# A change to a kernel

A Trainium2 kernel in raw Bass. Each change is traced through the code before it is run; then its result is given, and at the end why.

## The inputs

From the reference program:

~~~python
kernel_name = 'mk_seq_preln_d1_jaxref_r4_6f2c23'
~~~

The reference program's inputs, by name, type and shape:

~~~text
L0_attn_x: float32 [2, 2048, 256]
L0_attn_Wq: float32 [256, 256]
L0_attn_bq: float32 [256]
L0_attn_Wk: float32 [256, 256]
L0_attn_bk: float32 [256]
L0_attn_Wv: float32 [256, 256]
L0_attn_bv: float32 [256]
L0_attn_Wo: float32 [256, 256]
L0_attn_bo: float32 [256]
L0_ffn_gate_w: float32 [8, 256]
L0_ffn_up_w: float32 [8, 256, 256]
L0_ffn_up_b: float32 [8, 256]
L0_ffn_down_w: float32 [8, 256, 256]
L0_ffn_down_b: float32 [8, 256]
L0_ffn_sh_up_w: float32 [256, 256]
L0_ffn_sh_up_b: float32 [256]
L0_ffn_sh_down_w: float32 [256, 256]
L0_ffn_sh_down_b: float32 [256]
~~~

## The kernel

This version passes the check below. Parts that the changes do not touch are left out, as marked.

~~~python
from contextlib import ExitStack
import concourse.bass as bass
from concourse import mybir
P = 128
ALU = mybir.AluOpType
ACT = mybir.ActivationFunctionType
AX_X = mybir.AxisListType.X
F32 = mybir.dt.float32
F32R = mybir.dt.float32r
B, T, D = 2, 2048, 256
H, DH = 16, 16
NE = 8
HID = 256
TOK = 512
CH = TOK // P
NT = B * T // TOK
TPB = T // TOK
KC = D // P
HG = 4
NG = H // HG
HH = H // KC
SLOT = 32
VW = DH + 1
EPS_LN = 1e-5
EPS_DEN = 1e-6
GAP = [
    [("CORE", 0)],
    [("CORE", 1), ("U", 0)],
    [("CORE", 2), ("T", 0)],
    [("CORE", 3), ("U", 1), ("OT", 0)],
# ... lines 31 to 46 stand in the diff
]
GAPS = len(GAP)
FRONT = ("LN1", "Q", "K", "EXP", "MAP", "V", "KT")
# ... lines 50 to 56 stand in the diff
    for products in GAP:
        for name, k in products:
            if name in NO_BANK:
                continue
            for product in ([("A", 2 * k), ("A", 2 * k + 1)] if name == "CORE" else [(name, k)]):
                last = k % 2 if product in FRONT_ORDER else 1 - last
                bank_of[product] = last
                place[product] = count[last]
                count[last] += 1
    return bank_of, place, count
# ... lines 67 to 75 stand in the diff
def build(nc, x, w_att, w_up, w_down, w_gate, b_qk, b_vo, b_up, b_down, ident_in, causal_in, select_in, rank_in, out):
    with ExitStack() as ctx:
        def sb(name, shape, dtype=F32):
            return ctx.enter_context(nc.sbuf_tensor(name, shape, dtype))
        def sem(name):
            return ctx.enter_context(nc.semaphore(name))
        att_hi = [sb(f"w{m}_hi", [P, KC, D], F32R) for m in ATT_MATS]
        att_lo = [sb(f"w{m}_lo", [P, KC, D], F32R) for m in ATT_MATS]
        up_hi = sb("up_hi", [P, NE + 1, KC, HID], F32R)
        up_lo = sb("up_lo", [P, NE + 1, KC, HID], F32R)
        down_hi = sb("down_hi", [P, NE + 1, KC, D], F32R)
        down_lo = sb("down_lo", [P, NE + 1, KC, D], F32R)
        gate_hi = sb("gate_hi", [P, KC, P], F32R)
        gate_lo = sb("gate_lo", [P, KC, P], F32R)
        bdown_hi = sb("bdown_hi", [P, D], F32R)
        bdown_lo = sb("bdown_lo", [P, D], F32R)
        select = sb("select_r", [P, NE], F32R)
        stage = [sb(f"stage{i}", [P, KC * D]) for i in range(NUM_STAGE)]
        ident = sb("ident_sb", [P, P])
        causal = sb("causal_sb", [P, P])
        rank = sb("rank_sb", [P, CH, NE])
        select_f = sb("select_f", [P, NE])
        bqk = sb("bqk", [P, 2 * KC])
        bqk_minus = sb("bqk_minus", [P, 2 * KC])
        bvo = sb("bvo", [P, 2, D])
        bup = sb("bup", [P, (NE + 1) * KC])
        minus_half = sb("minus_half", [P, CH])
        x_in = sb("x_in", [P, 2, CH, D])
        x2 = sb("x2", [P, 2, CH, D])
        xn_q = sb("xn_q", [P, CH * D])
        xn = xn_q[:, :].rearrange("p (c d) -> p c d", c=CH)
        q_map = xn_q[:, :].rearrange("p (k n) -> p k n", k=KC)
        xT_hi = sb("xT_hi", [P, KC, TOK], F32R)
        xT_lo = sb("xT_lo", [P, KC, TOK], F32R)
        q_diag = sb("q_diag", [P, 2, H, P])
        k_map = sb("k_map", [P, KC, TOK])[:, :, :]
        k_tok = sb("k_tok", [P, CH, D])
        v_slot = sb("v_slot", [P, CH, H, SLOT])
        work = sb("work", [P, 2, TOK])
        above = {"Q": k_tok[:, :, :].rearrange("p (k j) d -> p k (j d)", k=KC), "K": work[:, :, :]}
# ... lines 116 to 128 left out
        var1, var = sb("var1", [P, CH]), sb("var", [P, CH])
        rstd1, rstd = sb("rstd1", [P, CH]), sb("rstd", [P, CH])
# ... lines 131 to 140 left out
        h_hi = sb("h_hi", [P, KC, TOK], F32R)
        h_lo = sb("h_lo", [P, KC, TOK], F32R)
        ab = [ctx.enter_context(nc.psum_tensor(f"ab{i}", [P, TOK], F32)) for i in range(2)]
        ob = ctx.enter_context(nc.psum_tensor("ob", [P, TOK], F32))
# ... lines 145 to 154 stand in the diff
        small_lo = sem("small_lo")
        x_loaded = sem("x_loaded")
        ln1_stats, ln1_mean, ln1_var = sem("ln1_stats"), sem("ln1_mean"), sem("ln1_var")
        ln1_rstd, xn_ready, x_biased = sem("ln1_rstd"), sem("xn_ready"), sem("x_biased")
        ab_full = [sem(f"ab_full{i}") for i in range(2)]
        ab_free = [sem(f"ab_free{i}") for i in range(2)]
        ob_free = sem("ob_free")
# ... lines 162 to 168 stand in the diff
        den_ready, rden_ready = sem("den_ready"), sem("rden_ready")
        ln2_stats, ln2_mean, ln2_var = sem("ln2_stats"), sem("ln2_mean"), sem("ln2_var")
        ln2_rstd, x2n_ready = sem("ln2_rstd"), sem("x2n_ready")
        router = sem("router")
        router_exp = sem("router_exp")
        combT_ready = sem("combT_ready")
        z_full = sem("z_full")
        h_ready = sem("h_ready")
        cb_full = sem("cb_full")
        h_scaled, h_hi_ready, h_lo_ready = sem("h_scaled"), sem("h_hi_ready"), sem("h_lo_ready")
        down_done, y_summed = sem("down_done"), sem("y_summed")
        out_ready = sem("out_ready")
        out_stored = sem("out_stored")
        def f32(ap):
            return ap.bitcast(F32)
# ... lines 184 to 193 left out
        def before(product, t):
# ... lines 195 to 200 left out
            if isinstance(t, int) and t <= 0:
                return FIRST[product] if t == 0 else -1
            return FIRST_COUNT[b] + PER_STEP[b] * (t - 1) + PLACE[product]
        def at_free(product, t):
            n = before(product, t)
            return max(n, 0) if isinstance(n, int) else n
        def at_full(product, t):
            if isinstance(t, int) and t < 0:
# ... lines 209 to 212 left out
        def full_sem(product):
            return ab_full[BANK[product]]
        def free_sem(product):
            return ab_free[BANK[product]]
# ... lines 217 to 229 stand in the diff
            return range(min(first, len(mats)), min(first + per, len(mats)))
        block = ctx.enter_context(nc.Block())
        @block.sync
# ... lines 233 to 250 stand in the diff
                    sp.dma_start(q_diag[DH * i:DH * (i + 1), c % 2, :, :].rearrange(
                        "p (k i) n -> p i k n", k=KC)[:, i, :, :],
                        q_map[DH * i:DH * (i + 1), :, P * c:P * (c + 1)]).then_inc(q_spread[c % 2], 16)
            def step(t_core, t_front, t_exp):
                spread_q(t_core, 2)
                spread_q(t_core, 3)
                if t_front is not None:
                    if not (isinstance(t_front, int) and t_front + 1 >= NT):
                        sp.wait_ge(free_sem(("OP", CH - 1)), at_full(("OP", CH - 1), t_core))
                        load_x(t_front + 1)
                    spread_q(t_front, 0)
                    spread_q(t_front, 1)
                if t_exp is not None:
                    store(t_exp)
            def store(t):
                sp.wait_ge(out_ready, after(out_ready, 2 * (t + 1)))
                sp.dma_start(out_rows[t], x2[:, t % 2, :, :]).then_inc(out_stored, 16)
            sp.sem_inc(out_ready, 2)
            sp.sem_inc(h_ready, 2)
            sp.sem_inc(h_lo_ready, 2)
            sp.sem_inc(cb_full, 1)
            sp.sem_inc(down_done, 1)
# ... lines 273 to 286 stand in the diff
            for g in range(GAPS):
                for n in mats_of_gap(g):
                    load_mat(n)
                if g == 2:
# ... lines 291 to 293 left out
                if g == 11:
                    sp.wait_ge(free_sem(("OP", CH - 1)), at_full(("OP", CH - 1), 0))
# ... lines 296 to 299 left out
            with sp.Fori(1, NT - 2) as t:
                step(t, t + 1, t - 1)
            step(NT - 2, NT - 1, NT - 3)
            step(NT - 1, None, NT - 2)
            store(NT - 1)
# ... lines 305 to 328 stand in the diff
                        if name == "OP" and t_core is not None:
                            pool.wait_ge(ln2_var, CH * t_core + c + 1)
                            pool.tensor_tensor(rstd[:, c:c + 1], var[:, c:c + 1], minus_half[:, c:c + 1],
# ... lines 332 to 348 stand in the diff
            step(NT - 1, None, NT - 2)
        @block.tensor
        def _(pe):
            def split_product(dst, w_hi, w_lo, x_hi, x_lo, first, last):
                pe.matmul(dst, w_hi, x_hi, start=first, stop=False)
                pe.matmul(dst, w_hi, x_lo, start=False, stop=False)
                return pe.matmul(dst, w_lo, x_hi, start=False, stop=last)
            def project(name, k, t):
                m = ATT_MATS.index(name.lower())
                pe.wait_ge(free_sem((name, k)), at_free((name, k), t))
                for kc in range(KC):
                    last = split_product(bank((name, k))[:, :], att_hi[m][:, kc, P * k:P * (k + 1)],
                                         att_lo[m][:, kc, P * k:P * (k + 1)], xT_hi[:, kc, :], xT_lo[:, kc, :],
                                         kc == 0, kc == KC - 1)
                last.then_inc(full_sem((name, k)), 1)
            def core(c, half, t):
                groups = (2 * half, 2 * half + 1)
                if half == 0:
                    if c % 2 == 0:
# ... lines 368 to 374 stand in the diff
                    pe.matmul(bank(("A", NG * c + g))[:, :], k_map[:, k, P * c:P * (c + 1)],
                              q_diag[:, c % 2, HG * g:HG * (g + 1), :], start=True, stop=True)\
                        .then_inc(full_sem(("A", NG * c + g)), 1)
                if half == 0:
# ... lines 379 to 382 left out
                    else:
                        pe.wait_ge(free_sem(("U", c - 1)), at_full(("U", c - 1), t))
                for g in groups:
                    k = g * HG // HH
                    for i in range(HG):
                        head = HG * g + i
                        at = SLOT * (head % HH)
                        pe.matmul(ob[SLOT * i:SLOT * (i + 1), P * g:P * (g + 1)], state[:, c % 2, k, at:at + SLOT],
                                  q_diag[:, c % 2, head, :], start=g == 0, stop=False, skip_group_check=True)
                for g in groups:
                    pe.wait_ge(free_sem(("A", NG * c + g)), at_full(("A", NG * c + g), t))
                    for i in range(HG):
                        last = pe.matmul(ob[SLOT * i:SLOT * (i + 1), P * g:P * (g + 1)],
                                         v_slot[:, c, HG * g + i, :], work[:, g % 2, P * i:P * (i + 1)],
                                         start=False, stop=True, skip_group_check=True)
                    last.then_inc(group_done, 1)
            def attention_product(name, c, t):
                if name in ("EXP", "REXP", "MAP"):
                    return
                if name == "CORE":
                    core(c // 2, c % 2, t)
                    return
                if name in ("Q", "K"):
# ... lines 406 to 411 stand in the diff
                    return
                if name == "LG":
                    pe.wait_ge(free_sem(("X2T", CH - 1)), at_full(("X2T", CH - 1), t))
                    pe.wait_ge(ob_free, OB_PER_TILE * t + CH)
                    for kc in range(KC):
                        last = split_product(ob[:, :], gate_hi[:, kc, :], gate_lo[:, kc, :],
                                             x2T_hi[:, t % 2, kc, :], x2T_lo[:, t % 2, kc, :],
                                             kc == 0, kc == KC - 1)
                    last.then_inc(ob_logits, 1)
                    return
                if name == "LGT":
                    pe.wait_ge(ob_free, OB_PER_TILE * t + CH + 1)
                    part_from_wait(pe)
                    for j in range(CH):
                        last = pe.transpose(ob[:, NE * j:NE * (j + 1)], o_slot[0:NE, P * j:P * (j + 1)],
                                            ident[0:NE, 0:NE])
                    last.then_inc(ob_logitsT, 1)
# ... lines 429 to 431 left out
                if name == "LN1":
                    pe.wait_ge(xn_ready, t + 1)
                    pe.wait_ge(free_sem(product), at_free(product, t))
                    for j in range(CH):
                        last = pe.transpose(dst[:, P * j:P * (j + 1)], xn[:, j, P * c:P * (c + 1)], ident[:, :])
# ... lines 437 to 443 stand in the diff
                            last = split_product(dst[:, D * j:D * (j + 1)], xT_hi[:, kc, at:at + P],
# ... lines 445 to 451 stand in the diff
                            at = P * (2 * c + j)
                            last = pe.transpose(dst[:, D * j + P * k:D * j + P * (k + 1)],
                                                k_map[:, k, at:at + P], ident[:, :])
                if name == "U":
                    for source in (("KT", c // 2),):
                        assert not other_bank(("KT", c // 2), ("V", c // 2))
# ... lines 458 to 460 left out
                    for k in range(KC):
                        last = pe.matmul(dst[:, HH * VW * k:HH * VW * (k + 1)], k_tok[:, c, P * k:P * (k + 1)],
                                         v_slot[:, c, HH * k:HH * (k + 1), 0:VW], start=True, stop=True)
                if name == "T":
                    pe.wait_ge(ob_free, OB_PER_TILE * t + c + 1)
                    pe.wait_ge(free_sem(product), at_free(product, t))
                    for g in range(NG):
                        last = pe.transpose(dst[:, P * g:P * (g + 1)], o_slot[:, P * g:P * (g + 1)], ident[:, :])
                if name == "OT":
                    if other_bank(product, ("T", c)):
                        pe.wait_ge(free_sem(("T", c)), at_full(("T", c), t))
                    pe.wait_ge(free_sem(product), at_free(product, t))
# ... lines 473 to 478 stand in the diff
                    for kc in range(KC):
                        last = split_product(dst[:, 0:D], oT_hi[:, kc, :], oT_lo[:, kc, :],
                                             att_hi[3][:, kc, :], att_lo[3][:, kc, :], kc == 0, kc == KC - 1)
                if name == "X2T":
                    pe.wait_ge(x2n_ready, CH * t + c + 1)
                    pe.wait_ge(free_sem(product), at_free(product, t))
                    for k in range(KC):
                        last = pe.transpose(dst[:, P * k:P * (k + 1)], x2n[:, P * k:P * (k + 1)], ident[:, :])
                last.then_inc(full_sem(product), 1)
            def attention_gap(g, t_core, t_front):
                for name, c in GAP[g]:
                    t = t_front if (name, c) in FRONT_ORDER else t_core
                    if t is not None:
                        attention_product(name, c, t)
            def up(e, t):
                for m in range(KC):
                    pe.wait_ge(h_ready, after(h_ready, KC * ((NE + 1) * t + e - 1) + m + 1))
                    for kc in range(KC):
                        last = split_product(zb[m][:, :], up_hi[:, e, kc, P * m:P * (m + 1)],
                                             up_lo[:, e, kc, P * m:P * (m + 1)], x2T_hi[:, t % 2, kc, :],
                                             x2T_lo[:, t % 2, kc, :], kc == 0, kc == KC - 1)
                    last.then_inc(z_full, 1)
            def share_transpose(t):
                pe.wait_ge(router, ROUTER_STEPS * (t + 1))
                pe.wait_ge(down_done, after(down_done, KC * NE * t))
                for j in range(CH):
                    last = pe.transpose(cb[0:SLOT, P * j:P * (j + 1)], comb[:, j, :], ident[:, :])
                last.then_inc(cb_full, 1)
# ... lines 507 to 525 left out
            def down(e, t):
                for k in range(KC):
                    pe.wait_ge(h_lo_ready, after(h_lo_ready, KC * (NE + 1) * t + KC * e + k + 1))
                    for c in range(CH):
                        last = down_chunk(e, k, c, False)
                    last.then_inc(down_done, 1)
            def down_last(t):
                for k in range(KC):
                    pe.wait_ge(h_lo_ready, after(h_lo_ready, KC * (NE + 1) * t + KC * NE + k + 1))
                    for c in range(CH):
                        last = down_chunk(NE, k, c, k == KC - 1)
                        if k == KC - 1 and c % 2 == 1:
                            last.then_inc(y_summed, 1)
            def step(t_core, t_front, t_exp):
                for g in range(GAPS):
                    attention_gap(g, t_core, t_front)
                    if t_exp is None:
                        continue
                    e = g // 2
                    if e <= NE and g % 2 == 0:
                        up(e, t_exp)
                        if e == 0:
                            share_transpose(t_exp)
                    if e <= NE and g % 2 == 1:
                        if e == 0:
                            pe.wait_ge(combT_ready, t_exp + 1)
                        if e < NE:
                            share_broadcast(e, t_exp)
                        if e == 0:
                            down_bias(t_exp)
                        if e > 0:
# ... lines 557 to 569 stand in the diff
            step(NT - 1, None, NT - 2)
            step(None, None, NT - 1)
# ... lines 572 to 578 stand in the diff
                if name == "LN1":
                    act.wait_ge(full_sem(product), at_full(product, t))
                    act.activation(xT_hi[:, c, :], bank(product)[:, :], ACT.Copy).then_inc(xT_hi_ready, 1)
                if name in ("Q", "K"):
                    n = KC * (name == "K") + c
                    act.wait_ge(full_sem(product), at_full(product, t))
                    below = (q_map if name == "Q" else k_map)[:, c, :]
                    act.activation(below, bank(product)[:, :], ACT.Relu, scale=-1.0,
                                   bias=bqk_minus[:, n:n + 1]).then_inc(below_ready, 1)
# ... lines 588 to 596 stand in the diff
                        if other_bank(product, ("U", CH - 1)):
                            act.wait_ge(full_sem(("U", CH - 1)), at_full(("U", CH - 1), t - 1))
                    act.activation(k_tok[:, 2 * c:2 * c + 2, :], bank(product)[:, :].rearrange(
                        "p (j d) -> p j d", j=2), ACT.Copy).then_inc(free_sem(product), 1)
                if name == "CORE" and c % 2 == 1:
                    act.wait_ge(group_done, NG * (CH * t + c // 2 + 1))
                    if c // 2 > 0:
                        act.wait_ge(full_sem(("T", c // 2 - 1)), at_full(("T", c // 2 - 1), t))
                    else:
                        act.wait_ge(ob_logitsT, after(ob_logitsT, t))
                    act.activation(o_slot[:, :], ob[:, :], ACT.Copy).then_inc(ob_free, 1)
                if name == "OT":
                    act.wait_ge(full_sem(product), at_full(product, t))
                    if c > 0 and other_bank(product, ("OP", c - 1)):
                        act.wait_ge(full_sem(("OP", c - 1)), at_full(("OP", c - 1), t))
                    act.activation(oT_hi[:, :, :], bank(product)[:, 0:D].rearrange("p (k n) -> p k n", k=KC),
                                   ACT.Copy).then_inc(oT_hi_ready, 1)
                if name == "X2T":
                    act.wait_ge(full_sem(product), at_full(product, t))
                    act.activation(x2T_hi[:, t % 2, :, P * c:P * (c + 1)],
                                   bank(product)[:, 0:D].rearrange("p (k n) -> p k n", k=KC),
                                   ACT.Copy).then_inc(x2T_hi_ready, 1)
                if name == "LG":
                    act.wait_ge(ob_logits, t + 1)
                    act.wait_ge(full_sem(("T", CH - 1)), at_full(("T", CH - 1), t))
                    act.activation(o_slot[0:NE, :], ob[0:NE, :], ACT.Copy).then_inc(ob_free, 1)
                if name == "REXP":
                    act.wait_ge(router, after(router, ROUTER_STEPS * t + 2))
                    act.activation(r_e[:, :, :], r_a[:, :, :], ACT.Exp).then_inc(router_exp, 1)
# ... lines 626 to 630 left out
            def hidden(e, t):
                for m in range(KC):
                    act.wait_ge(z_full, KC * ((NE + 1) * t + e) + m + 1)
                    act.wait_ge(h_lo_ready, after(h_lo_ready, KC * ((NE + 1) * t + e - 1) + m + 1))
                    act.activation(h[:, m, :], zb[m][:, :], ACT.Silu,
                                   bias=bup[:, KC * e + m:KC * e + m + 1]).then_inc(h_ready, 1)
            def hidden_hi(e, t):
                for m in range(KC):
# ... lines 639 to 646 left out
                    act.activation(h_hi[:, m, :], h[:, m, :], ACT.Copy).then_inc(h_hi_ready, 1)
            def step(t_core, t_front, t_exp):
                for g in range(GAPS):
                    attention_gap(g, t_core, t_front)
                    if t_exp is None:
                        for n in mats_of_gap(g):
                            split_hi(n)
                        continue
                    e = g // 2
                    if e > 0 and g % 2 == 0:
                        hidden_hi(e - 1, t_exp)
                    if e <= NE and g % 2 == 0:
                        hidden(e, t_exp)
# ... lines 660 to 674 stand in the diff
            with act.Fori(1, NT - 1) as t:
                step(t, t + 1, t - 1)
            step(NT - 1, None, NT - 2)
            step(None, None, NT - 1)
        @block.vector
        def _(dve):
            def per_token(ap, n):
                return ap.unsqueeze(2).to_broadcast([P, CH, n])
            def input_stats(t):
                dve.wait_ge(x_loaded, 16 * (t + 1))
                dve.wait_ge(ln1_rstd, after(ln1_rstd, t))
                for c in range(CH):
                    last = dve.bn_stats(stats1[:, c, :], x_in[:, t % 2, c, :])
                last.then_inc(ln1_stats, 1)
                dve.wait_ge(ln1_stats, t + 1)
                part_from_wait(dve)
                for c in range(CH):
                    last = dve.bn_aggr(mv1[:, c, :], stats1[:, c, :])
                last.then_inc(ln1_mean, 1)
                dve.wait_ge(ln1_mean, t + 1)
                dve.tensor_scalar(var1[:, :], mv1[:, :, 1], EPS_LN, None, ALU.add).then_inc(ln1_var, 1)
            def norm_input(t):
                dve.wait_ge(ln1_rstd, t + 1)
                dve.wait_ge(q_spread[0], after(q_spread[0], 32 * HH * t))
                dve.wait_ge(q_spread[1], after(q_spread[1], 32 * HH * t))
                for c in range(CH):
                    last = dve.tensor_scalar(xn[:, c, :], x_in[:, t % 2, c, :], mv1[:, c, 0:1], rstd1[:, c:c + 1],
                                             ALU.subtract, ALU.mult)
                last.then_inc(xn_ready, 1)
            def attention_product(name, c, t):
                product = (name, c)
                if name == "LN1":
# ... lines 707 to 716 stand in the diff
                        dve.wait_ge(group_done, after(group_done, NG * CH * t))
                    dve.tensor_tensor(v_slot[:, 2 * c:2 * c + 2, :, 0:DH],
                                      bank(product)[:, :].rearrange("p (j h d) -> p j h d", j=2, h=H),
                                      bvo[:, 0:1, :].rearrange("p j (h d) -> p j h d", h=H).to_broadcast(
                                          [P, 2, H, DH]), ALU.add).then_inc(free_sem(product), 1)
                if name == "U":
                    if c == 0:
                        dve.wait_ge(state_ready, t + 1)
                    else:
                        dve.wait_ge(free_sem(("U", c - 1)), at_full(("U", c - 1), t))
# ... lines 727 to 729 left out
                    dve.tensor_tensor(dst, bank(product)[:, 0:H * VW].rearrange("p (h w) -> p h w", h=H),
                                      slots(c % 2), ALU.add).then_inc(free_sem(product), 1)
# ... lines 732 to 752 left out
                if name == "OT":
                    dve.wait_ge(oT_hi_ready, CH * t + c + 1)
                    dve.tensor_tensor(oT_lo[:, :, :], bank(product)[:, 0:D].rearrange("p (k n) -> p k n", k=KC),
                                      f32(oT_hi[:, :, :]), ALU.subtract).then_inc(free_sem(product), 1)
                if name == "OP":
# ... lines 758 to 762 left out
                    dve.tensor_tensor(x2[:, t % 2, c, :], bank(product)[:, 0:D], x_in[:, t % 2, c, :],
                                      ALU.add).then_inc(free_sem(product), 1)
                    dve.wait_ge(free_sem(product), at_full(product, t))
                    part_from_wait(dve)
                    dve.bn_stats(stats[:, c, :], x2[:, t % 2, c, :]).then_inc(ln2_stats, 1)
# ... lines 768 to 771 left out
                    dve.tensor_scalar(var[:, c:c + 1], mv[:, c, 1:2], EPS_LN, None, ALU.add).then_inc(ln2_var, 1)
                if name == "X2T":
                    dve.wait_ge(x2T_hi_ready, CH * t + c + 1)
                    dve.tensor_tensor(x2T_lo[:, t % 2, :, P * c:P * (c + 1)],
                                      bank(product)[:, 0:D].rearrange("p (k n) -> p k n", k=KC),
                                      f32(x2T_hi[:, t % 2, :, P * c:P * (c + 1)]),
                                      ALU.subtract).then_inc(free_sem(product), 1)
# ... lines 779 to 783 left out
            def take_state(t):
                dve.wait_ge(free_sem(("U", CH - 1)), at_full(("U", CH - 1), t - 1))
                dve.wait_ge(group_done, after(group_done, NG * CH * t))
                dve.tensor_copy(slots(0), carry[:, (t % TPB + TPB - 1) // TPB, :, :]).then_inc(state_ready, 1)
            def norm_residual(c, t):
                n = CH * t + c + 1
                dve.wait_ge(ln2_rstd, after(ln2_rstd, n))
                if c > 0:
                    dve.wait_ge(full_sem(("X2T", c - 1)), at_full(("X2T", c - 1), t))
                dve.tensor_scalar(x2n[:, :], x2[:, t % 2, c, :], mv[:, c, 0:1], rstd[:, c:c + 1],
                                  ALU.subtract, ALU.mult).then_inc(x2n_ready, 1)
            def route(part, t):
                done = [0, 2, 8, 16][part:part + 1]
                def then(ins):
                    done[0] += 1
                    ins.then_inc(router, 1)
                    dve.wait_ge(router, after(router, ROUTER_STEPS * t + done[0]))
                lgT = ob[:, 0:CH * NE].rearrange("p (c e) -> p c e", c=CH)
                m, s, rs, p1, at1, p2, at2, tot = (r_s[:, i, :] for i in range(8))
                if part == 0:
                    then(dve.tensor_reduce(m, lgT, AX_X, ALU.max))
                    then(dve.tensor_tensor(r_a[:, :, :], lgT, per_token(m, NE), ALU.subtract))
                if part == 1:
                    dve.wait_ge(router_exp, t + 1)
                    then(dve.tensor_reduce(s, r_e[:, :, :], AX_X, ALU.add))
                    then(dve.reciprocal(rs, s))
                    then(dve.tensor_tensor(r_p[:, :, :], r_e[:, :, :], per_token(rs, NE), ALU.mult))
                    then(dve.tensor_reduce(p1, r_p[:, :, :], AX_X, ALU.max))
                    then(dve.tensor_tensor(r_b[:, :, :], r_p[:, :, :], per_token(p1, NE), ALU.is_equal))
                    then(dve.tensor_tensor(r_b[:, :, :], r_b[:, :, :], rank[:, :, :], ALU.mult))
                if part == 2:
                    then(dve.tensor_reduce(at1, r_b[:, :, :], AX_X, ALU.max))
                    then(dve.tensor_tensor(r_first[:, :, :], r_b[:, :, :], per_token(at1, NE), ALU.is_equal))
                    then(dve.scalar_tensor_tensor(out=r_rest[:, :, :], in0=r_first[:, :, :], scalar=-2.0,
                                                  in1=r_p[:, :, :], op0=ALU.mult, op1=ALU.add))
                    then(dve.tensor_reduce(p2, r_rest[:, :, :], AX_X, ALU.max))
                    then(dve.tensor_tensor(r_b[:, :, :], r_rest[:, :, :], per_token(p2, NE), ALU.is_equal))
                    then(dve.tensor_tensor(r_b[:, :, :], r_b[:, :, :], rank[:, :, :], ALU.mult))
                    then(dve.tensor_reduce(at2, r_b[:, :, :], AX_X, ALU.max))
                    then(dve.tensor_tensor(r_b[:, :, :], r_b[:, :, :], per_token(at2, NE), ALU.is_equal))
                if part == 3:
                    then(dve.tensor_tensor(r_b[:, :, :], r_b[:, :, :], r_first[:, :, :], ALU.add))
                    then(dve.tensor_tensor(r_b[:, :, :], r_b[:, :, :], r_p[:, :, :], ALU.mult))
                    then(dve.scalar_tensor_tensor(out=tot, in0=p1, scalar=1e-20, in1=p2, op0=ALU.add, op1=ALU.add))
                    then(dve.reciprocal(rs, tot))
                    then(dve.tensor_tensor(r_b[:, :, :], r_b[:, :, :], per_token(rs, NE), ALU.mult))
                    dve.wait_ge(cb_full, after(cb_full, CB_PER_TILE * (t - 1) + 1))
                    then(dve.tensor_copy(comb[:, :, 0:NE].bitcast(F32R), r_b[:, :, :]))
                    then(dve.tensor_tensor(comb[:, :, NE:2 * NE].bitcast(F32R), r_b[:, :, :], comb[:, :, 0:NE],
                                           ALU.subtract))
                    assert done[0] == ROUTER_STEPS
            def attention_gap(g, t_core, t_front):
                if g == 0 and t_core is not None:
                    take_state(t_core)
                for name, c in GAP[g]:
                    t = t_front if (name, c) in FRONT_ORDER else t_core
                    if t is not None:
                        attention_product(name, c, t)
                if g + 1 < GAPS and t_core is not None:
# ... lines 843 to 854 stand in the diff
                    dve.wait_ge(h_ready, after(h_ready, n + 1))
                    if m == 0:
                        dve.wait_ge(cb_full, after(cb_full, CB_PER_TILE * t + 2 + e))
                    dve.tensor_tensor(h[:, m, :], cb[:, :], h[:, m, :], ALU.mult).then_inc(h_scaled, 1)
            def hidden_lo(e, t):
                for m in range(KC):
# ... lines 861 to 866 left out
                    dve.tensor_tensor(h_lo[:, m, :], h[:, m, :], f32(h_hi[:, m, :]),
                                      ALU.subtract).then_inc(h_lo_ready, 1)
            def add_residual(t):
                for j in range(2):
                    dve.wait_ge(y_summed, after(y_summed, 2 * t + j + 1))
                    at = x2[:, t % 2, 2 * j:2 * j + 2, :]
                    dve.tensor_tensor(at, yb[j][:, :].rearrange("p (j d) -> p j d", j=2), at,
                                      ALU.add).then_inc(out_ready, 1)
# ... lines 875 to 899 stand in the diff
            step(NT - 1, None, NT - 2)
            step(None, None, NT - 1)
def kernel(**inputs):
    import numpy as np
# ... lines 904 to 909 left out
    gate = np.zeros((D, P), np.float32)
    gate[:, :NE] = a["L0_ffn_gate_w"].T
    b_down = np.zeros((P, D), np.float32)
    b_down[0:NE] = a["L0_ffn_down_b"]
    b_down[NE:2 * NE] = a["L0_ffn_down_b"]
    b_down[2 * NE] = a["L0_ffn_sh_down_b"]
    select = np.zeros((P, NE), np.float32)
    for e in range(NE):
        select[[e, NE + e], e] = 1.0
    b_up = np.concatenate([a["L0_ffn_up_b"], a["L0_ffn_sh_up_b"][None]])
# ... lines 920 to 941 left out
~~~

## The check

Each version is built for the chip and then run in the instruction-level simulator with its race detector on. The run must end, and the outputs must be finite and agree with the reference within bounds. A version can fail by a data race, a semaphore race, a deadlock, NaN or inf, wrong values, a read of memory that it has not written, or a refusal by the build. The simulator fills memory that was never written with NaN and refuses most reads of bytes that still belong to an earlier tile. The race detector takes semaphore waits and drains, with what follows from them, as order. Queue order serves between TensorE's matmuls and transposes, except in the row-tile case below; on another engine it does not order a compute instruction's write after an earlier compute instruction's read, whatever the distance. It also counts as data races, when nothing orders them, two engines on one PSUM bank and 32-partition quadrant, reads included; two matmuls from different row tiles of one tiling mode into one bank and quadrant; and two Pool instructions in which different Q7 cores both read or both write the same 16 partitions, the cores being counted from each operand's start partition. A wait on an engine's compute instruction covers its earlier compute instructions. Most reads of SBUF or PSUM bytes last written under another tensor's name are refused, padding included.

## Change 1, to the kernel above

~~~diff
--- before.py
+++ after.py
@@ -31,16 +31,16 @@
     [("CORE", 4), ("T", 1), ("OP", 0)],
     [("CORE", 5), ("U", 2), ("OT", 1)],
     [("CORE", 6), ("T", 2), ("OP", 1)],
-    [("CORE", 7), ("X2T", 0), ("U", 3), ("OT", 2)],
-    [("T", 3), ("OP", 2)],
+    [("CORE", 7), ("OT", 2), ("X2T", 0)],
+    [("U", 3), ("T", 3), ("OP", 2)],
     [("X2T", 1), ("OT", 3)],
     [("X2T", 2), ("OP", 3)],
     [("LN1", 0), ("LN1", 1)],
     [("Q", 0), ("X2T", 3)],
     [("LG", 0), ("Q", 1)],
     [("LGT", 0), ("K", 0)],
-    [("K", 1), ("REXP", 0), ("EXP", 0)],
-    [("MAP", 0), ("V", 0)],
+    [("K", 1), ("REXP", 0), ("EXP", 0), ("EXP", 1)],
+    [("MAP", 0), ("MAP", 1), ("V", 0)],
     [("V", 1)],
     [("KT", 0)],
     [("KT", 1)],
@@ -50,7 +50,8 @@
 FRONT_ORDER = [p for products in GAP for p in products if p[0] in FRONT]
 NO_BANK = ("LG", "LGT", "EXP", "REXP", "MAP")
 STATS_AT = 8
-BEFORE_LN1 = 10
+BEFORE_LN1 = 9
+MAP_AT = 16
 ROUTE_AT = 16
 def assign_banks():
     bank_of, place, count, last = {}, {}, [0, 0], 1
@@ -67,9 +68,13 @@
 BANK, PLACE, PER_STEP = assign_banks()
 FRONT_BANKED = [p for p in FRONT_ORDER if p[0] not in NO_BANK]
 FIRST = {p: [q for q in FRONT_BANKED if BANK[q] == BANK[p]].index(p) for p in FRONT_BANKED}
+FIRST_FRONT = [("LN1", 0), ("LN1", 1), ("Q", 0), ("Q", 1), ("EXP", 0), ("MAP", 0), ("K", 0), ("K", 1), ("EXP", 1),
+               ("MAP", 1), ("V", 0), ("V", 1), ("KT", 0), ("KT", 1)]
+assert [p for p in FIRST_FRONT if p[0] not in NO_BANK] == FRONT_BANKED
 FIRST_COUNT = [len([q for q in FRONT_BANKED if BANK[q] == b]) for b in range(2)]
 ATT_MATS = ("q", "k", "v", "o")
 NUM_STAGE = 2
+NUM_ATT = len(ATT_MATS) + 1
 CB_PER_TILE = 1 + NE
 OB_PER_TILE = CH + 1
 ROUTER_STEPS = 23
@@ -145,10 +150,11 @@
         cb = ctx.enter_context(nc.psum_tensor("cb", [P, TOK], F32))
         zb = [ctx.enter_context(nc.psum_tensor(f"zb{i}", [P, TOK], F32)) for i in range(KC)]
         yb = [ctx.enter_context(nc.psum_tensor(f"yb{i}", [P, TOK], F32)) for i in range(KC)]
-        const_loaded = sem("const_loaded")
-        stage_loaded = [sem(f"stage_loaded{i}") for i in range(NUM_STAGE)]
+        ident_loaded, bias_loaded, const_loaded = sem("ident_loaded"), sem("bias_loaded"), sem("const_loaded")
+        stage_loaded = [sem(f"stage_loaded{i}") for i in range(NUM_ATT)]
         mat_hi = sem("mat_hi")
         mat_lo = sem("mat_lo")
+        half_set, slots_zeroed = sem("half_set"), sem("slots_zeroed")
         zeroed = sem("zeroed")
         slots_set = sem("slots_set")
         small_hi = sem("small_hi")
@@ -162,7 +168,7 @@
         ob_logits, ob_logitsT = sem("ob_logits"), sem("ob_logitsT")
         xT_hi_ready, oT_hi_ready, x2T_hi_ready = sem("xT_hi_ready"), sem("oT_hi_ready"), sem("x2T_hi_ready")
         below_ready, exp_ready = sem("below_ready"), sem("exp_ready")
-        mapped = sem("mapped")
+        queries_mapped, keys_mapped = sem("queries_mapped"), sem("keys_mapped")
         q_spread = [sem(f"q_spread{i}") for i in range(2)]
         state_ready = sem("state_ready")
         group_done = sem("group_done")
@@ -217,13 +223,23 @@
         mats = [(att_hi[i][:, :, :], att_lo[i][:, :, :], w_att[i]) for i in range(3)]
         mats.append((gate_hi[:, :, :], gate_lo[:, :, :], w_gate))
         mats.append((att_hi[3][:, :, :], att_lo[3][:, :, :], w_att[3]))
-        NUM_ATT = len(mats)
+        assert len(mats) == NUM_ATT
         for e in range(NE + 1):
             mats.append((up_hi[:, e], up_lo[:, e], w_up[e]))
             mats.append((down_hi[:, e], down_lo[:, e], w_down[e]))
+        def stage_index(n):
+            return n if n < NUM_ATT else (n - NUM_ATT) % NUM_STAGE
         def staged(n):
             width = mats[n][2].shape[2]
-            return stage[n % NUM_STAGE][:, 0:KC * width].rearrange("p (k n) -> p k n", k=KC)
+            i = stage_index(n)
+            if i < NUM_STAGE:
+                flat = stage[i][:, :]
+            else:
+                flat = x2[:, 0, :, :].rearrange("p c d -> p (c d)")[:, KC * D * (i - NUM_STAGE):KC * D * (i - NUM_STAGE + 1)] \
+                    if i < NUM_STAGE + 2 else x2[:, 1, 0:KC, :].rearrange("p c d -> p (c d)")
+            return flat[:, 0:KC * width].rearrange("p (k n) -> p k n", k=KC)
+        def loads_of_stage(n):
+            return len([m for m in range(n + 1) if stage_index(m) == stage_index(n)])
         def mats_of_gap(g):
             per = -(-(len(mats) - NUM_ATT) // (GAPS - 2))
             first = NUM_ATT + per * g
@@ -233,18 +249,19 @@
         def _(sp):
             x_rows = x.rearrange("(t c p) d -> t p c d", c=CH, p=P)
             out_rows = out.rearrange("(t c p) d -> t p c d", c=CH, p=P)
-            consts = [(bqk[:, :], b_qk), (bvo[:, :, :], b_vo), (ident[:, :], ident_in), (causal[:, :], causal_in),
-                      (select_f[:, :], select_in), (rank[:, :, :], rank_in), (bup[:, :], b_up)]
+            consts = [(bvo[:, :, :], b_vo), (causal[:, :], causal_in), (select_f[:, :], select_in),
+                      (rank[:, :, :], rank_in), (bup[:, :], b_up), (h[:, 0, 0:D], b_down)]
             def load_mat(n):
-                if n >= NUM_STAGE:
-                    sp.wait_ge(mat_lo, n - NUM_STAGE + 1)
-                    sp.wait_ge(mat_hi, n - NUM_STAGE + 1)
-                sp.dma_start(staged(n), mats[n][2]).then_inc(stage_loaded[n % NUM_STAGE], 16)
+                if n >= NUM_ATT:
+                    last = max(m for m in range(n) if stage_index(m) == stage_index(n))
+                    sp.wait_ge(mat_lo, last + 1)
+                    sp.wait_ge(mat_hi, last + 1)
+                sp.dma_start(staged(n), mats[n][2]).then_inc(stage_loaded[stage_index(n)], 16)
             def load_x(t):
                 sp.dma_start(x_in[:, t % 2, :, :], x_rows[t]).then_inc(x_loaded, 16)
             def spread_q(t, c):
                 if c == 0:
-                    sp.wait_ge(mapped, 2 * t + 1)
+                    sp.wait_ge(queries_mapped, t + 1)
                     sp.wait_ge(zeroed, after(zeroed, 1))
                 sp.wait_ge(group_done, after(group_done, NG * CH * t + NG * (c - 1)))
                 for i in range(HH):
@@ -273,14 +290,16 @@
             sp.sem_inc(y_summed, 1)
             sp.sem_inc(out_stored, 16)
             load_x(0)
-            for n in range(2):
-                load_mat(n)
+            sp.dma_start(ident[:, :], ident_in).then_inc(ident_loaded, 16)
+            load_mat(0)
+            sp.dma_start(bqk[:, :], b_qk).then_inc(bias_loaded, 16)
+            load_mat(1)
+            load_mat(2)
             for dst, src in consts:
                 sp.dma_start(dst, src).then_inc(const_loaded, 16)
-            sp.wait_ge(zeroed, 1)
-            sp.dma_start(h[:, 0, 0:D], b_down).then_inc(const_loaded, 16)
-            for n in range(2, NUM_ATT):
+            for n in range(3, NUM_ATT):
                 load_mat(n)
+            sp.wait_ge(ln1_stats, 1)
             load_x(1)
             spread_q(0, 0)
             spread_q(0, 1)
@@ -305,24 +324,29 @@
             sp.wait_ge(out_stored, after(out_stored, 16 * NT))
         @block.gpsimd
         def _(pool):
-            pool.memset(q_diag[:, :, :, :], 0.0)
-            pool.memset(minus_half[:, :], -0.5)
+            def input_rstd(t):
+                pool.wait_ge(ln1_var, t + 1)
+                pool.tensor_tensor(rstd1[:, :], var1[:, :], minus_half[:, :], ALU.pow).then_inc(ln1_rstd, 1)
+            pool.memset(minus_half[:, :], -0.5).then_inc(half_set, 1)
             pool.memset(carry[:, :, :, :], 0.0)
             pool.memset(comb[:, :, :], 0.0)
-            pool.memset(v_slot[:, :, :, :], 0.0)
+            pool.memset(v_slot[:, :, :, :], 0.0).then_inc(slots_zeroed, 1)
+            pool.wait_ge(half_set, 1)
+            input_rstd(0)
+            pool.memset(q_diag[:, :, :, :], 0.0)
             pool.memset(state[:, :, :, :], 0.0)
             pool.memset(f32(combT[:, :]), 0.0).then_inc(zeroed, 1)
             pool.wait_ge(zeroed, 1)
             def split_lo(n):
                 pool.wait_ge(mat_hi, n + 1)
                 pool.tensor_tensor(mats[n][1], staged(n), f32(mats[n][0]), ALU.subtract).then_inc(mat_lo, 1)
-            def input_rstd(t):
-                pool.wait_ge(ln1_var, t + 1)
-                pool.tensor_tensor(rstd1[:, :], var1[:, :], minus_half[:, :], ALU.pow).then_inc(ln1_rstd, 1)
             def bias_input(t):
                 pool.wait_ge(xn_ready, t + 1)
                 pool.tensor_tensor(x_in[:, t % 2, :, :], x_in[:, t % 2, :, :],
                                    bvo[:, 1:2, :].to_broadcast([P, CH, D]), ALU.add).then_inc(x_biased, 1)
+            def map_keys(t):
+                pool.wait_ge(exp_ready, 2 * (t + 1))
+                pool.tensor_tensor(k_map, k_map, above["K"], ALU.add).then_inc(keys_mapped, 1)
             def step(t_core, t_front, t_exp):
                 for g in range(GAPS):
                     for name, c in GAP[g]:
@@ -332,17 +356,17 @@
                                                ALU.pow).then_inc(ln2_rstd, 1)
                     if g == STATS_AT and t_front is not None:
                         input_rstd(t_front)
-                    if g == BEFORE_LN1 and t_front is not None:
+                    if g == BEFORE_LN1 + 1 and t_front is not None:
                         bias_input(t_front)
+                    if g == MAP_AT and t_front is not None:
+                        map_keys(t_front)
                     if t_exp is None:
                         for n in mats_of_gap(g):
                             split_lo(n)
-            for n in range(NUM_ATT):
-                split_lo(n)
-                if n == 0:
-                    pool.wait_ge(const_loaded, 16 * 8)
-                    input_rstd(0)
+            map_keys(0)
+            pool.wait_ge(const_loaded, 16 * 6)
             bias_input(0)
+            pool.wait_ge(mat_lo, NUM_ATT)
             step(0, 1, None)
             with pool.Fori(1, NT - 1) as t:
                 step(t, t + 1, t - 1)
@@ -368,7 +392,7 @@
                         pe.wait_ge(q_spread[0], 16 * HH * (2 * t + c // 2 + 1))
                     else:
                         pe.wait_ge(q_spread[1], 16 * HH * (2 * t + c // 2 + 1))
-                    pe.wait_ge(mapped, 2 * (t + 1))
+                    pe.wait_ge(keys_mapped, t + 1)
                 for g in groups:
                     k = g * HG // HH
                     pe.wait_ge(free_sem(("A", NG * c + g)), at_free(("A", NG * c + g), t))
@@ -406,6 +430,7 @@
                     if (name, c) == ("Q", 0):
                         if isinstance(t, int) and t == 0:
                             pe.wait_ge(mat_lo, 2)
+                            pe.wait_ge(mat_hi, 2)
                         pe.wait_ge(free_sem(("LN1", 1)), at_full(("LN1", 1), t))
                         pe.wait_ge(free_sem(("LN1", 0)), at_full(("LN1", 0), t))
                     project(name, c, t)
@@ -437,7 +462,7 @@
                 if name == "V":
                     pe.wait_ge(free_sem(product), at_free(product, t))
                     if isinstance(t, int) and t == 0:
-                        pe.wait_ge(mat_lo, NUM_ATT)
+                        pe.wait_ge(mat_lo, ATT_MATS.index("v") + 1)
                     for j in range(2):
                         at = P * (2 * c + j)
                         for kc in range(KC):
@@ -445,7 +470,7 @@
                                                  xT_lo[:, kc, at:at + P], att_hi[2][:, kc, :], att_lo[2][:, kc, :],
                                                  kc == 0, kc == KC - 1)
                 if name == "KT":
-                    pe.wait_ge(mapped, 2 * (t + 1))
+                    pe.wait_ge(keys_mapped, t + 1)
                     pe.wait_ge(free_sem(product), at_free(product, t))
                     for j in range(2):
                         for k in range(KC):
@@ -473,6 +498,8 @@
                     for k in range(KC):
                         last = pe.transpose(dst[:, P * k:P * (k + 1)], o_tok[:, P * k:P * (k + 1)], ident[:, :])
                 if name == "OP":
+                    if c == 0 and isinstance(t, int) and t == 0:
+                        pe.wait_ge(mat_lo, NUM_ATT)
                     if other_bank(product, ("OT", c)):
                         pe.wait_ge(free_sem(("OT", c)), at_full(("OT", c), t))
                     pe.wait_ge(free_sem(product), at_free(product, t))
@@ -557,13 +584,13 @@
                             down(e - 1, t_exp)
                     if g == GAPS - 1:
                         down_last(t_exp)
-            pe.wait_ge(const_loaded, 16 * 8)
-            pe.wait_ge(slots_set, 1)
-            for name, c in FRONT_ORDER:
+            pe.wait_ge(ident_loaded, 16)
+            for name, c in FIRST_FRONT:
                 attention_product(name, c, 0)
             step(0, 1, None)
             pe.wait_ge(mat_lo, len(mats))
             pe.wait_ge(small_lo, 1)
+            pe.wait_ge(slots_set, 1)
             pe.wait_ge(small_hi, 2)
             with pe.Fori(1, NT - 1) as t:
                 step(t, t + 1, t - 1)
@@ -572,7 +599,7 @@
         @block.scalar
         def _(act):
             def split_hi(n):
-                act.wait_ge(stage_loaded[n % NUM_STAGE], 16 * (n // NUM_STAGE + 1))
+                act.wait_ge(stage_loaded[stage_index(n)], 16 * loads_of_stage(n))
                 act.activation(mats[n][0], staged(n), ACT.Copy).then_inc(mat_hi, 1)
             def attention_product(name, c, t):
                 product = (name, c)
@@ -588,9 +615,9 @@
                     act.activation(above[name][:, c, :], bank(product)[:, :], ACT.Relu,
                                    bias=bqk[:, n:n + 1]).then_inc(free_sem(product), 1)
                 if name == "EXP":
-                    act.wait_ge(below_ready, 2 * KC * (t + 1))
-                    for z in (q_map, k_map):
-                        act.activation(z, z, ACT.Exp, scale=-1.0).then_inc(exp_ready, 1)
+                    z = (q_map, k_map)[c]
+                    act.wait_ge(below_ready, 2 * KC * t + KC * (c + 1))
+                    act.activation(z, z, ACT.Exp, scale=-1.0).then_inc(exp_ready, 1)
                 if name == "KT":
                     act.wait_ge(full_sem(product), at_full(product, t))
                     if c == 0:
@@ -660,15 +687,17 @@
                         if e == 0:
                             act.wait_ge(cb_full, after(cb_full, CB_PER_TILE * t_exp + 1))
                             act.activation(combT[0:SLOT, :], cb[0:SLOT, :], ACT.Copy).then_inc(combT_ready, 1)
-            for n in range(NUM_ATT):
-                split_hi(n)
-                if n == 0:
-                    act.wait_ge(const_loaded, 16 * 8)
-                    act.activation(select[:, :], select_f[:, :], ACT.Copy).then_inc(small_hi, 1)
-                    act.activation(bdown_hi[:, :], h[:, 0, 0:D], ACT.Copy).then_inc(small_hi, 1)
+            split_hi(0)
+            split_hi(1)
             act.wait_ge(slots_set, 2)
-            for name, c in FRONT_ORDER:
+            for name, c in FIRST_FRONT:
                 attention_product(name, c, 0)
+                if (name, c) == ("LN1", 1):
+                    for n in range(2, NUM_ATT):
+                        split_hi(n)
+            act.wait_ge(const_loaded, 16 * 6)
+            act.activation(select[:, :], select_f[:, :], ACT.Copy).then_inc(small_hi, 1)
+            act.activation(bdown_hi[:, :], h[:, 0, 0:D], ACT.Copy).then_inc(small_hi, 1)
             step(0, 1, None)
             act.wait_ge(small_lo, 1)
             act.wait_ge(zeroed, 1)
@@ -707,10 +736,9 @@
                     dve.wait_ge(xT_hi_ready, KC * t + c + 1)
                     dve.tensor_tensor(xT_lo[:, c, :], bank(product)[:, :], f32(xT_hi[:, c, :]),
                                       ALU.subtract).then_inc(free_sem(product), 1)
-                if name == "MAP":
-                    for i, (z, relu) in enumerate(((q_map, above["Q"]), (k_map, above["K"]))):
-                        dve.wait_ge(exp_ready, 2 * t + i + 1)
-                        dve.tensor_tensor(z, z, relu, ALU.add).then_inc(mapped, 1)
+                if name == "MAP" and c == 0:
+                    dve.wait_ge(exp_ready, 2 * t + 1)
+                    dve.tensor_tensor(q_map, q_map, above["Q"], ALU.add).then_inc(queries_mapped, 1)
                 if name == "V":
                     dve.wait_ge(full_sem(product), at_full(product, t))
                     if c == 0:
@@ -843,12 +871,6 @@
                     for name, c in GAP[g + 1]:
                         if name == "X2T":
                             norm_residual(c, t_core)
-                if g == STATS_AT and t_front is not None:
-                    input_stats(t_front)
-                if g == BEFORE_LN1 and t_front is not None:
-                    norm_input(t_front)
-                if ROUTE_AT <= g < ROUTE_AT + 3 and t_core is not None:
-                    route(1 + g - ROUTE_AT, t_core)
             def scale(e, t):
                 for m in range(KC):
                     n = KC * ((NE + 1) * t + e) + m
@@ -875,25 +897,40 @@
             def step(t_core, t_front, t_exp):
                 for g in range(GAPS):
                     attention_gap(g, t_core, t_front)
-                    if t_exp is None:
-                        continue
-                    if g > 0 and g % 2 == 0:
+                    if t_exp is not None and g > 0 and g % 2 == 0:
                         hidden_lo(g // 2 - 1, t_exp)
-                    if g // 2 < NE and g % 2 == 1:
+                    if t_exp is not None and g // 2 < NE and g % 2 == 1:
                         scale(g // 2, t_exp)
+                    if g == STATS_AT and t_front is not None:
+                        input_stats(t_front)
+                    if g == BEFORE_LN1 and t_front is not None:
+                        norm_input(t_front)
+                    if ROUTE_AT <= g < ROUTE_AT + 3 and t_core is not None:
+                        route(1 + g - ROUTE_AT, t_core)
                 if t_exp is not None:
                     add_residual(t_exp)
-            dve.wait_ge(zeroed, 1)
+            def split_lo(n):
+                dve.wait_ge(mat_hi, n + 1)
+                dve.tensor_tensor(mats[n][1], staged(n), f32(mats[n][0]), ALU.subtract).then_inc(mat_lo, 1)
+            input_stats(0)
+            dve.wait_ge(slots_zeroed, 1)
             dve.memset(v_slot[:, :, :, DH:VW], 1.0)
             dve.memset(comb[:, :, 2 * NE:2 * NE + 1], 1.0).then_inc(slots_set, 1)
-            dve.wait_ge(const_loaded, 16 * 8)
+            norm_input(0)
+            dve.wait_ge(bias_loaded, 16)
             dve.tensor_scalar(bqk_minus[:, :], bqk[:, :], -1.0, None, ALU.mult).then_inc(slots_set, 1)
+            split_lo(0)
+            split_lo(1)
+            for name, c in FIRST_FRONT:
+                attention_product(name, c, 0)
+                if (name, c) == ("LN1", 1):
+                    split_lo(2)
+                if (name, c) == ("MAP", 0):
+                    for n in range(3, NUM_ATT):
+                        split_lo(n)
+                    dve.wait_ge(const_loaded, 16 * 6)
             dve.wait_ge(small_hi, 2)
             dve.tensor_tensor(bdown_lo[:, :], h[:, 0, 0:D], f32(bdown_hi[:, :]), ALU.subtract).then_inc(small_lo, 1)
-            input_stats(0)
-            norm_input(0)
-            for name, c in FRONT_ORDER:
-                attention_product(name, c, 0)
             step(0, 1, None)
             with dve.Fori(1, NT - 1) as t:
                 step(t, t + 1, t - 1)
~~~

### Trace

**Step 1, hunks in order.**
- GAP: U3 moves to gap 8, OT2 goes before X2T0, EXP and MAP become two entries each. Touches banks ab0/ab1.
- BEFORE_LN1 becomes 9, MAP_AT 16 is new. FIRST_FRONT orders the prologue; NUM_ATT = 5.
- Semaphores: ident_loaded, bias_loaded, five stage_loaded, half_set, slots_zeroed; `mapped` splits into queries_mapped and keys_mapped.
- staged: matrices 2 to 4 are staged in `x2`.
- SP: load order, b_down among six consts, the zeroed wait dropped, load_x(1) after ln1_stats.
- Pool: memset order, early rstd, map_keys; the first five split_lo leave it.
- PE: keys_mapped waits, mat_lo/mat_hi waits, slots_set moved behind step 0.
- ACT: prologue split, EXP per half, small copies after the front.
- DVE: MAP only for q, prologue split_lo, the zeroed wait dropped, stats/norm/route moved behind hidden_lo/scale.

**Step 2, banks.** Alternating from last = 1: gap 6 gives A12:0, A13:1, T2:0, OP1:1. Gap 7 gives A14:0, A15:1, OT2:0, X2T0:1. Gap 8 gives U3:0, T3:1, OP2:0; gap 9 X2T1:1, OT3:0; gap 10 X2T2:1, OP3:0. Front products go by k%2, and X2T3 is 1 as Q0 left last = 0. Places and counts are derived from the same list. PE issues in list order. In the last step X2T3 sits behind an unissued LN1 1, as it already did at that place; lines 195-200, which treat `before`, are left out. The assert on FIRST_FRONT holds: LN1, Q, K, V, KT in pairs.
Does OT3 (bank 0) overwrite oT_hi while OP2 reads? Same bank, so its PE at_free counts OP2 freed. OT2 against OP1 differs in bank, and `act.wait_ge(full_sem(("OP", c - 1))` applies. T3 and OT2 differ, but any consumer of T3's full count follows PE's earlier OT2 reads. Closed.

**Step 3, gap order as a cycle.** DVE gap 6 ends with norm_residual(0), needing OP0's rstd (Pool gap 4). PE gap 7: CORE7, OT2 (T2 from gap 6), X2T0. ACT does CORE7's copy after T2 full, then OT2. Gap 8: U3, T3 (ob_free 5t+4 from CORE7), OP2. norm_residual(1) at the end of gap 8 waits for X2T0, PE gap 7. No wait reaches forward.

**Step 4, DVE stats after scale.** Gap 9: scale(4) waits h_ready (ACT gap 8) and cb_full (PE gap 9, behind X2T1 and OT3). Neither needs norm_input. Pool gap 10 waits ln2_var of OP3, then xn_ready from DVE gap 9; PE reads xn in gap 11. norm_input overwrites q_map: its q_spread waits 32*HH*t cover all four spreads of the current tile, the last wanted by CORE6 in gap 6. Route parts run in gaps 16 to 18 after REXP in gap 15. No cycle.

**Step 5, staging in x2.** KC*D = 512 floats. Index 2 covers x2[:,0] floats 0:512, index 3 starts at 512 (gate uses 256), index 4 is x2[:,1,0:2], exactly 512. Can DVE's OP 0 at t=0 overwrite x2 while split_lo still reads? Queue order would not serve. OP's full count comes from PE, which first does `pe.wait_ge(mat_lo, NUM_ATT)`; all five subtractions are then done, and each followed its ACT copy through mat_hi. That line closes it.
Later loads: n=5 has index 0, last=0, waits mat_lo 1 and mat_hi 1; split_hi waits 32. n=6: 2 and 2. n=7: last=5, waits 6. n=22: index 1, last=20, waits 21. Consistent.

**Step 6, mat_lo from two engines.** DVE gives increments 1 to 5; Pool begins only after `pool.wait_ge(mat_lo, NUM_ATT)`. No threshold can be met by mixed increments. PE reads: Q waits 2, V waits 3, gate is read by LG, after OP 0's wait on 5.

**Step 7, split of `mapped`.** above["Q"] is k_tok, which ACT's KT overwrites. PE's KT now waits only keys_mapped, given by Pool. Is DVE's read of k_tok by MAP 0 finished? KT0 is in bank 0 right after V0, and `pe.wait_ge(free_sem(product), at_free(product, t))` needs V0's free, given by DVE after MAP 0 in its queue. The increment covers earlier instructions; KT1 follows V1 likewise. Ordered.
map_keys waits `exp_ready, 2 * (t + 1)`: EXP 0 and EXP 1, both ACT, after K's Relu writes to work. Next DVE writes of work follow A products, and PE's core waits keys_mapped first. k_map is rewritten by ACT only after K's full count, issued by PE after KT. Pool touches SBUF only, a legal operand set.
EXP waits: t=0 gives 2 and 4; t=1 gives 6 and 8; KC increments each for Q and K. queries_mapped for SP is t+1, one per tile.

**Step 8, dropped zeroed wait on DVE.** carry, comb and v_slot memsets precede slots_zeroed, so they are covered. The memset of `state` comes later; does take_state(0) race with it? `slots` is defined in left-out lines; take it as state. Before step 0 DVE waits `small_hi, 2`. ACT gives that after KT 1, whose full count follows PE's `keys_mapped` wait, and Pool's map_keys follows `pool.wait_ge(zeroed, 1)`. Ordered. PE's core reads of state's padding follow the same keys_mapped wait. v_slot's ones precede DVE's V increments, so moving PE's slots_set is harmless; PE first reads select and bdown in the loop, after small_lo and small_hi.

**Step 9, constants.** PE uses ident after ident_loaded. ACT's bqk use follows slots_set 2, which follows bias_loaded. DVE waits const_loaded 96 before V (bvo), and so before causal and rank; Pool before bias_input. Six DMAs, the threshold is their full total. b_down in h is read by ACT and DVE; ACT's hidden begins after small_lo 1. No printed Pool memset touches h, so dropping SP's zeroed wait loses nothing visible. bup is read by ACT after its own const wait.
x_loaded: load_x(1) waits ln1_stats 1, itself after 16 was seen, so the two loads cannot mix; load_x(2) follows OP3, after DVE's gap 8 stats of tile 1.

**Step 10, prologue progress.** Pool's minus_half precedes pow through half_set. DVE: stats, slots_zeroed, norm (rstd from Pool), bias, split_lo 0 and 1 after ACT's split_hi 0 and 1, LN1. ACT waits slots_set 2, does LN1, then split_hi 2 to 4; PE's Q has mat_lo 2. DVE reaches MAP 0 after EXP 0, then the remaining splits, const, V. Pool map_keys after EXP 1, then KT, ACT small_hi, DVE small_lo. Nothing circular; Pool's mat_lo 5 wait comes after map_keys.

**Step 11, forecast.** No fault remains. The riskiest new accesses are staging in x2, closed by PE's mat_lo wait in OP, and k_tok's overwrite, closed by KT's at_free behind V. Left-out lines of `before` and `slots` leave a small doubt. A pass is expected.

Verdict before the run: it passes the check (chance of passing: 88 in 100).

### Result

The version passed the check.

## Why change 1 passed

A near version failed with a semaphore race:

~~~text
SemaphoreRace: SP (I-73) increments semaphore 116:x_loaded from 16 to 32 and is not ordered after DVE (I-3944)'s wait for it >= 16, which can be met by SP (I-59) (incremented it to 16) and also by this update: on hardware the wait may pass after either.
~~~

From that version to this one:

~~~diff
--- before.py
+++ after.py
@@ -300,4 +300,5 @@
             for n in range(3, NUM_ATT):
                 load_mat(n)
+            sp.wait_ge(ln1_stats, 1)
             load_x(1)
             spread_q(0, 0)
@@ -924,9 +925,9 @@
                 attention_product(name, c, 0)
                 if (name, c) == ("LN1", 1):
-                    dve.wait_ge(const_loaded, 16 * 6)
                     split_lo(2)
                 if (name, c) == ("MAP", 0):
                     for n in range(3, NUM_ATT):
                         split_lo(n)
+                    dve.wait_ge(const_loaded, 16 * 6)
             dve.wait_ge(small_hi, 2)
             dve.tensor_tensor(bdown_lo[:, :], h[:, 0, 0:D], f32(bdown_hi[:, :]), ALU.subtract).then_inc(small_lo, 1)
~~~

`x_loaded` is shared by successive x tiles: DVE's `input_stats(0)` waits for 16, while `load_x(1)` raises the count to 32. The rule behind the message is that an increment which a wait did not count, but which could also meet it, must be ordered after that wait or after the increments that the wait counted.

`sp.wait_ge(ln1_stats, 1)` before `load_x(1)` provides that order. The first `ln1_stats` increment sits on DVE's `bn_stats`, which follows its wait for 16; no printed `sp.sem_inc` seeds this semaphore.

The near version lacks that line, and its message names exactly this: SP (I-73) from 16 to 32, DVE (I-3944) waiting for 16, SP (I-59) as the intended source.

The old kernel was protected indirectly. `load_mat(4)` waited for `mat_lo` 3; Pool's second and third `split_lo` followed `input_rstd(0)`, which waits `ln1_var` 1, and DVE gives that after its wait on `x_loaded`. The change moves those splits to DVE and makes `load_mat` wait only for `n >= NUM_ATT`, so the chain vanishes.

The Trainium skill (DMA page) warns that two DMAs in flight on one semaphore can fill one count together, with stale partitions observed on trn2. The near version could read stale rows of x on a chip; that was not run.

The trace in hindsight. Step 9 decided it: "load_x(1) waits ln1_stats 1, itself after 16 was seen, so the two loads cannot mix". That is the line whose absence failed in the near run, though step 11 ranked the x2 staging and the k_tok overwrite as riskier. The trace did not note that the old `mat_lo` chain had given this order before. Steps 2 and 8 leaned on left-out lines: `before`, and `slots` taken as `state`; the pass settles both doubts for the simulator only.

To carry over. When a prologue's load waits are dropped or its work moves to another engine, check every semaphore shared by successive DMAs: where a consumer waits for the earlier count and not for the full total, the later DMA's issue needs a wait that follows the consumer's wait for the earlier count, or a wait for the earlier DMA's full count.
